# A change to a kernel

A Trainium2 kernel in raw Bass. Each change is traced through the code before it is run; then its result is given, and at the end why.

## The inputs

From the reference program:

~~~python
kernel_name = 'mk_early_fusion_embed_d1_tok_img768_r4_3b362c'
~~~

The reference program's inputs, by name, type and shape:

~~~text
x: float32 [8, 3, 128, 128]
x_txt: int32 [8, 128]
itok_BS_0_4999: int32 [8, 128]
mask_BS_i0_1: int32 [8, 128]
pos_BS: int32 [8, 128]
L0_tok_patch_w: float32 [192, 3, 16, 16]
L0_tok_patch_b: float32 [192]
L0_tok_ln_g: float32 [192]
L0_tok_ln_b: float32 [192]
L0_tok_qkv_w: float32 [192, 576]
L0_tok_qkv_b: float32 [576]
L0_tok_proj_w: float32 [192, 192]
L0_tok_proj_b: float32 [192]
L0_tok_ff1_w: float32 [192, 768]
L0_tok_ff1_b: float32 [768]
L0_tok_ff2_w: float32 [768, 192]
L0_tok_ff2_b: float32 [192]
L0_txt_word_table: float32 [30522, 192]
L0_txt_domain_table: float32 [1250, 128]
L0_txt_pos_table: float32 [128, 192]
L0_txt_type_table: float32 [2, 192]
L0_txt_proj_w: float32 [192, 128]
L0_txt_proj_b: float32 [192]
L0_txt_ln_gamma: float32 [192]
L0_txt_ln_beta: float32 [192]
L0_attn_ln1_g: float32 [192]
L0_attn_ln1_b: float32 [192]
L0_attn_attn_qkv_w: float32 [192, 576]
L0_attn_attn_qkv_b: float32 [576]
L0_attn_attn_proj_w: float32 [192, 192]
L0_attn_attn_proj_b: float32 [192]
L0_attn_ssm_qkv_w: float32 [192, 576]
L0_attn_ssm_qkv_b: float32 [576]
L0_attn_ssm_out_w: float32 [192, 192]
L0_attn_ssm_out_b: float32 [192]
L0_attn_ssm_ln_g: float32 [192]
L0_attn_ssm_ln_b: float32 [192]
L0_attn_out_w: float32 [192, 192]
L0_attn_out_b: float32 [192]
L0_attn_mlp_w1: float32 [192, 768]
L0_attn_mlp_b1: float32 [768]
L0_attn_mlp_w2: float32 [768, 192]
L0_attn_mlp_b2: float32 [192]
L0_attn_lnm_g: float32 [192]
L0_attn_lnm_b: float32 [192]
L0_ffn_gate_w: float32 [16, 192]
L0_ffn_shared_wg: float32 [2, 192, 768]
L0_ffn_shared_wu: float32 [2, 192, 768]
L0_ffn_shared_wd: float32 [2, 768, 192]
L0_ffn_wg: float32 [16, 192, 768]
L0_ffn_wu: float32 [16, 192, 768]
L0_ffn_wd: float32 [16, 768, 192]
~~~

## The kernel

This version passes the check below. Parts that the changes do not touch are left out, as marked.

~~~python
import numpy as np
import concourse.bass as bass
from concourse import mybir
from contextlib import ExitStack
F32 = mybir.dt.float32
I32 = mybir.dt.int32
U32 = mybir.dt.uint32
ALU = mybir.AluOpType
ACT = mybir.ActivationFunctionType
AX = mybir.AxisListType
B = 8
IMG = 64
TXT = 128
L = IMG + TXT
D = 192
KC = 2
DC = D // KC
FF = 768
FM = FF // 128
NH, DH = 12, 16
HG = NH // 4
NI = B * IMG
IT = NI // 128
PAIRS = B // 2
PT = 2 * L
TP = PT // 128
NT = PAIRS * TP
NTOK = B * L
QC = L // 2
E_R, E_S = 16, 2
NE = E_R + E_S
TOPK = 2
RT = (TOPK * NTOK + E_R * 127) // 128
NEG = -10000.0
WINDOW = 64
# ... lines 36 to 41 stand in the diff
                  ("tok_k_b", HG), ("tok_proj_b", KC), ("ln1_g", KC), ("ln1_b", KC), ("q_b", HG), ("k_b", HG),
                  ("q2_b", HG), ("k2_b", HG), ("attn_proj_b", KC), ("ssm_ln_g", KC), ("ssm_ln_b", KC),
                  ("lnm_g", KC), ("lnm_b", KC), ("mlp_b1", FM)]:
# ... lines 45 to 54 left out
def build(nc, a, out):
    ctx = ExitStack()
    with ctx:
        def sb(name, shape, dt=F32):
            return ctx.enter_context(nc.sbuf_tensor(name, shape, dt))
        def sem(name):
            return ctx.enter_context(nc.semaphore(name))
        ident = sb("ident", [128, 128])
        ones = sb("ones", [1, 512])
# ... lines 64 to 68 left out
        w_qk = sb("w_qk", [DC, 4, KC, HG * 128])
        w_v = sb("w_v", [DC, KC, 2 * D])
# ... lines 71 to 76 left out
        w_m1 = sb("w_m1", [DC, KC, FF])
        w_m2 = sb("w_m2", [128, FM, D])
        w_gate = sb("w_gate", [DC, KC, E_R])
        minus_half = sb("minus_half", [128, 4])
        phi_b = sb("phi_b", [128, 2 * HG])
# ... lines 82 to 90 stand in the diff
        ones_sq = sb("ones_sq", [128, 128])
# ... lines 92 to 97 stand in the diff
        PS = ctx.enter_context(nc.psum_tensor("PS", [128, 8, 512], F32))
        ld_const = sem("ld_const")
        ld_patch = sem("ld_patch")
        ld_tok = sem("ld_tok")
        ld_txt = sem("ld_txt")
        ld_attn = sem("ld_attn")
        ld_moe = sem("ld_moe")
        ld_idx = sem("ld_idx")
        gathered = [sem(f"gathered{b}") for b in range(B)]
        set_up = sem("set_up")
        vs = sem("dve_step")
        stored = sem("stored")
# ... lines 110 to 116 stand in the diff
            d_m d_cnt d_slot zeroed scattered
            e_up e_sg e_gu e_dn e_acc
            r_w0 r_w1 r_d0 r_d1 r_x0 r_x1 r_xT r_xe r_g r_sg r_u r_h r_y r_ye r_st0 r_st1 fetched0 fetched1 fetched2 final""".split()
        S = {n: sem(n) for n in names}
# ... lines 121 to 135 left out
        zA = tb("zA", [128, IT, D])
# ... lines 137 to 149 left out
        words = tb("words", [128, B, D])
# ... lines 151 to 160 left out
        x3 = sb("x3", [128, NT, D])
        w_sgu = sb("w_sgu", [DC, E_S, 2, KC, FF])
        w_sdn = sb("w_sdn", [128, E_S, FM, D])
# ... lines 164 to 176 stand in the diff
        nm = tb2("nm", [QC, 2, 2])
        pb = tb2("pb", [QC, 2, SQ + 1])
        pts = tb2("pts", [QC + 1, 2, 3 * QC])
        lin = tb2("lin", [QC, 2, L + QC])
        aoT = tb2("aoT", [128, 2, HG, PT])
        slT = tb2("slT", [DC, KC, PT])
# ... lines 183 to 189 stand in the diff
        def tb3(name, shape, dt=F32):
            return scr3.enter_context(nc.sbuf_tensor(name, shape, dt))
        lg = tb3("lg", [128, NT, E_R])
        r1 = tb3("r1", [128, 4, NT])
        mask = tb3("mask", [128, NT, E_R])
        before = tb3("before", [128, NT, E_R])
        count = tb3("count", [128, E_R])
# ... lines 197 to 219 left out
        def col(name, i=0, n=128):
            return cols[0:n, COLS[name] + i:COLS[name] + i + 1]
        def row(name, n=D):
            return rows[0:1, ROWS[name]:ROWS[name] + n]
# ... lines 224 to 241 left out
        def _(sp):
# ... lines 243 to 248 left out
            for dst, name in ((pe_tab, "pe_tab"), (w_tff1, "w_tff1"), (w_tff2, "w_tff2"), (w_tq, "w_tq"),
                              (w_tk, "w_tk"), (w_tv, "w_tv"), (w_tproj, "w_tproj")):
                sp.dma_start(dst[:, :, :], a[name]).then_inc(ld_tok, 16)
            sp.dma_start(w_qk[:, :, :, :], a["w_qk"]).then_inc(ld_attn, 16)
            for dst, name in ((rank, "rank"), (w_v, "w_v"), (w_aproj, "w_aproj"), (w_sout, "w_sout"),
                              (w_out, "w_out"), (w_m1, "w_m1"), (w_m2, "w_m2"), (w_gate, "w_gate")):
                sp.dma_start(dst[:, :, :], a[name]).then_inc(ld_attn, 16)
            sp.dma_start(causal[:, :], a["causal"]).then_inc(ld_attn, 16)
            for dst, name in ((keep, "keep"), (pick_sum, "pick_sum"), (head_rows, "head_rows")):
                sp.dma_start(dst[:, :], a[name]).then_inc(ld_attn, 16)
            for dst, name in ((earlier, "earlier"), (steps, "steps"), (tile_no, "tile_no")):
                sp.dma_start(dst[:, :], a[name]).then_inc(ld_moe, 16)
            sp.wait_ge(set_up, 3)
            sp.dma_start(x_slots.rearrange("(i p) d -> p i d", p=128),
                         zeros[:, :].rearrange("p (o d) -> p o d", o=1).broadcast_to([128, RT, D])).then_inc(S["zeroed"], 16)
            sp.wait_ge(S["h_img"], IT)
            sp.wait_ge(S["h_txt"], B)
            for e in range(E_S):
                sp.dma_start(w_sgu[:, e, 0, :, :], a["shared_wg"][e]).then_inc(ld_moe, 16)
                sp.dma_start(w_sgu[:, e, 1, :, :], a["shared_wu"][e]).then_inc(ld_moe, 16)
                sp.dma_start(w_sdn[:, e, :, :], a["shared_wd"][e]).then_inc(ld_moe, 16)
            sp.wait_ge(S["d_slot"], 1)
            sp.wait_ge(S["scattered"], 16 * TOPK * NT)
            def load(i, n, j):
                static = isinstance(i, int)
                if not static or i >= 2:
                    sp.wait_ge(S["r_u"], i - 1)
                at = slice(i, i + 1) if static else bass.ds(i, 1)
                e = sp.value_load(expert[0:1, at], min_val=0, max_val=E_R - 1)
                for k, name in enumerate(("wg", "wu")):
                    sp.dma_start(w_rgu[:, j, k, :, :], a[name][bass.ds(e, 1)].rearrange("o p c n -> p (o c) n")).then_inc(S[f"r_w{j}"], 16)
# ... lines 280 to 283 left out
            for s in range(3):
                sp.wait_ge(S["final"], 4 * (s + 1))
                for t in range(4 * s, 4 * s + 4):
                    p, t = divmod(t, TP)
                    if t == 0:
                        for k in range(2):
                            sp.dma_start(out[2 * p + k, 0:IMG, :], acc[IMG * k:IMG * k + IMG, TP * p, :]).then_inc(stored, 16)
                    else:
                        sp.dma_start(out[2 * p + t - 1, IMG:L, :], acc[:, TP * p + t, :]).then_inc(stored, 16)
            sp.wait_ge(stored, 16 * 2 * B)
        @block.gpsimd
        def _(pool):
            pool.memset(ones[:, :], 1.0).then_inc(set_up, 1)
            pool.memset(minus_half[:, :], -0.5).then_inc(set_up, 1)
# ... lines 298 to 304 stand in the diff
            for b in range(B):
                for j, (dst, table) in enumerate(((words, "word_table"), (types, "type_table"), (poss, "pos_table"),
                                                  (dom, "domain_table"))):
                    pool.indirect_dma_start(dst[:, b, :], None, a[table],
                                            bass.IndirectOffsetOnAxis(ap=ids[:, j, b:b + 1].bitcast(U32), axis=0)
                                            ).then_inc(gathered[b], 16)
                if b == 3:
                    for i in range(IT):
                        pool.wait_ge(S["a_ve"], i + 1)
                        pool.tensor_tensor(rs[:, i:i + 1], ve[:, i:i + 1], minus_half[:, 0:1], ALU.pow).then_inc(S["a_rs"], 1)
            for b in range(B):
                pool.wait_ge(gathered[b], 64)
                pool.tensor_tensor(types[:, b, :], types[:, b, :], poss[:, b, :], ALU.add).then_inc(S["t_tp"], 1)
            pool.wait_ge(ld_txt, 48)
            def text_gain(b):
                pool.wait_ge(S["t_z"], b + 1)
                pool.tensor_tensor(zT_[:, b % 2, :], zT_[:, b % 2, :], gam_txt[:, :], ALU.mult).then_inc(S["t_g"], 1)
                pool.wait_ge(S["t_g"], b + 1)
                pool.tensor_tensor(h_sb[:, IT + b, :], zT_[:, b % 2, :], bet_txt[:, :], ALU.add).then_inc(S["h_txt"], 1)
            for b in range(B):
                pool.wait_ge(S["t_ve"], b + 1)
                pool.tensor_tensor(rsT[:, b:b + 1], veT[:, b:b + 1], minus_half[:, 0:1], ALU.pow).then_inc(S["t_rs"], 1)
# ... lines 327 to 363 stand in the diff
                    bb, g = divmod(n, HG)
                    pool.wait_ge(S["b_rc"], it * (8 * HG) + (4 * n + 4))
                    o, d = (x[:, n % 2, :].rearrange("p (y s) -> p y s", y=2) for x in (o_raw, o_rec))
                    pool.tensor_tensor(aoT[:, :, g, IMG * bb:IMG * bb + IMG], o[:, :, 0:IMG], d[:, :, 0:IMG], ALU.mult)
                    pool.tensor_tensor(aoT[:, :, g, 128 + TXT * bb:128 + TXT * bb + TXT], o[:, :, IMG:L], d[:, :, IMG:L],
                                       ALU.mult).then_inc(S["b_ao"], 1)
                for u in range(2 * NH):
                    bb, h = divmod(u, NH)
                    if u >= 2:
                        pool.wait_ge(S["b_att"], it * (2 * NH) + (u - 1))
                    pool.tensor_tensor(qx[:, u % 2, :, :], qk[:, 0:3:2, h // 4, L * bb:L * bb + L],
                                       head_rows[:, h % 4:h % 4 + 1].rearrange("p (a b) -> p a b", a=1).broadcast_to([128, 2, L]),
                                       ALU.mult).then_inc(S["b_qx"], 1)
                    if u >= 12 and u % 4 == 0:
                        scale_group(u // 4 - 3)
                for n in range(2 * HG - 3, 2 * HG):
# ... lines 380 to 391 stand in the diff
                for k in range(TOPK):
                    pool.indirect_dma_start(x_slots, bass.IndirectOffsetOnAxis(ap=slot[:, k, t:t + 1].bitcast(U32), axis=0),
                                            x3[:, t, :], None).then_inc(S["scattered"], 16)
            def store(i, n, j):
                pool.wait_ge(S["r_ye"], i + 3)
                at = slice(i, i + 1) if isinstance(i, int) else bass.ds(i, 1)
                pool.dma_start(y_tiles[at].rearrange("o p d -> p o d"), ys[:, j:j + 1, :]).then_inc(S[f"r_st{j}"], 16)
# ... lines 399 to 407 left out
        def _(act):
            act.wait_ge(ld_const, 48)
            act.wait_ge(S["a_zT"], IT)
            for c in range(KC):
                act.activation(xT[:, c, :], PS[0:DC, 4 + c, :], ACT.Identity, bias=col("tok_ln_b", c, DC),
                               scale=col("tok_ln_g", c, DC)).then_inc(S["a_xg"], 1)
# ... lines 414 to 418 left out
            def gelu_tanh(base):
                for m in range(FM):
                    bank = m % 4 if base == 0 else 2 + m % 4
# ... lines 422 to 441 left out
            for i in range(IT):
                act.wait_ge(S["a_sub"], i + 1)
                act.activation(pA[:, i % 2, :, :], pA[:, i % 2, :, :], ACT.Exp).then_inc(S["a_exp"], 1)
# ... lines 445 to 447 left out
                act.activation(ptA[:, :, :].rearrange("p h q -> p (h q)"),
                               PS[0:IMG, 4:7, :].rearrange("p a b -> p (a b)"), ACT.Copy).then_inc(S["a_ptc"], 1)
# ... lines 450 to 484 stand in the diff
                        act.wait_ge(S["b_o"], it * (2 * NH) + (u - 1))
                    act.activation(pts[:, u % 2, :], PS[0:QC + 1, 3, 0:3 * QC], ACT.Copy).then_inc(S["b_ptc"], 1)
                def group_out(n):
# ... lines 488 to 490 left out
                    act.activation(o_raw[:, n % 2, :], PS[:, 5 + n % HG, 0:2 * L], ACT.Copy).then_inc(S["b_oc"], 1)
# ... lines 492 to 504 left out
                def gain(done, ready, dst, g_name, b_name, bank):
                    act.wait_ge(S[ready], it * TP + TP)
                    for c in range(KC):
# ... lines 508 to 519 stand in the diff
            def shared(e):
                with act.Fori(0, 3) as s:
# ... lines 522 to 553 left out
        def _(dve):
# ... lines 555 to 557 left out
            def link(ins, alone=False):
                links[0] += 1
                ins.then_inc(vs, 1)
                dve.wait_ge(vs, links[1] + links[0])
                if alone:
                    carry()
# ... lines 564 to 568 left out
            dve.tensor_scalar(phi_b[:, :], cols[:, COLS["q2_b"]:COLS["q2_b"] + 2 * HG], 1e-4, None, ALU.add)
# ... lines 570 to 607 left out
            def less_maximum(i):
                dve.wait_ge(S["a_s"], i + 1)
                sc = PS[:, 0:4, 0:HG * IMG].rearrange("p r (g k) -> p r g k", k=IMG)
                link(dve.reduce_max(mxA[:, :].rearrange("p (r g) -> p r g", r=4), sc, AX.X))
                if i >= 2:
                    dve.wait_ge(S["a_pT"], i - 1)
# ... lines 614 to 624 stand in the diff
                    dve.wait_ge(S["a_on"], i)
                link(dve.reciprocal(rcA[:, :].rearrange("p (h o) -> p h o", o=1), o[:, :, DH:DH + 1]))
                dve.tensor_tensor(oA[:, i, :, :], o[:, :, 0:DH],
                                  rcA[:, :].rearrange("p (h o) -> p h o", o=1).broadcast_to([128, NH, DH]), ALU.mult
                                  ).then_inc(S["a_on"], 1)
            for c in range(KC):
                dve.wait_ge(S["a_pj"], c + 1)
                dve.scalar_tensor_tensor(y1T[:, c, :], PS[0:DC, c, :], col("tok_proj_b", c, DC), xT[:, c, :],
                                         ALU.add, ALU.add).then_inc(S["a_x1"], 1)
            def norm(src, dst, v, r, done, n, arrive=None):
                for t in range(TP):
                    if arrive is not None:
                        link(arrive(t), True)
                    ins = dve.bn_stats(st[:, t, :], src(t))
                link(ins, True)
                for t in range(TP):
                    ins = dve.bn_aggr(mv[:, t, :], st[:, t, :])
                link(ins)
                dve.tensor_scalar(ve[:, 0:TP], mv[:, 0:TP, 1], 1e-5, None, ALU.add).then_inc(S[v], 1)
                dve.wait_ge(S[r], n + 1)
# ... lines 645 to 670 stand in the diff
                        dve.wait_ge(S["b_dn"], it * (2 * HG) + (n + 1))
                        if n >= 2:
                            dve.wait_ge(S["b_ao"], it * (2 * HG) + (n - 1))
                    at = slice(QC * quarter, QC * quarter + QC)
                    dve.reciprocal(o_rec[:, n % 2, at], PS[:, 4, at]).then_inc(S["b_rc"], 1)
                for u in range(2 * NH):
                    dve.wait_ge(S["b_s"], it * (2 * NH) + (u + 1))
# ... lines 678 to 693 left out
                dve.wait_ge(S["c_so"], it * TP + TP)
                dve.wait_ge(S["c_x3c"], it + 1)
                norm(lambda t: PS[:, t, 0:D], lambda t: z[:, t, :], "c_ve1", "c_rs1", "c_z1", it)
                for c in range(KC):
                    dve.wait_ge(S["c_pj"], it * KC + (c + 1))
# ... lines 699 to 715 stand in the diff
            dve.wait_ge(S["c_lg"], 1)
            def over(v):
                return v.rearrange("p (t o) -> p t o", o=1).broadcast_to([128, NT, E_R])
            logits = PS[:, 2, 0:NT * E_R].rearrange("p (t e) -> p t e", e=E_R)
            link(dve.reduce_max(r1[:, 0, :], logits, AX.X))
            dve.tensor_tensor(lg[:, :, :], logits, over(r1[:, 0, :]), ALU.subtract).then_inc(S["c_ls"], 1)
# ... lines 722 to 725 left out
            for k in range(TOPK):
                top, first, hot = r1[:, 2 + k, :], r1[:, 0, :], chosen[:, k, :, :]
# ... lines 728 to 745 left out
            for t in range(NT):
                dst = before[:, t + 1, :] if t + 1 < NT else count[:, :]
# ... lines 748 to 782 left out
            def routed_sum(s):
                dve.wait_ge(S[f"fetched{s}"], 16 * TOPK * 4)
                dve.wait_ge(S["e_acc"], 4 + NT + 4 * (s + 1))
                for t in range(4 * s, 4 * s + 4):
                    for k in range(TOPK):
                        ins = dve.scalar_tensor_tensor(acc[:, t, :], yg[k][:, t, :], weight[:, k, t:t + 1], acc[:, t, :],
# ... lines 789 to 803 left out
        def _(pe):
            def accumulate(dst, pairs):
                for k, (lhs, rhs) in enumerate(pairs):
                    mm = pe.matmul(dst, lhs, rhs, start=(k == 0), stop=(k == len(pairs) - 1))
                return mm
# ... lines 809 to 864 left out
            def img_scores(i):
                if i >= 1:
                    pe.wait_ge(S["a_sub"], i)
                for w in range(2):
                    at = 128 * i + IMG * w
                    for r in range(4):
                        for g in range(HG):
                            mm = pe.matmul(PS[IMG * w:IMG * w + IMG, r, IMG * g:IMG * g + IMG],
# ... lines 873 to 875 left out
            def img_turn_outputs(i):
                pe.wait_ge(S["a_on"], i + 1)
                for c in range(KC):
                    mm = pe.transpose(PS[0:DC, 7, 256 + 128 * c:384 + 128 * c],
# ... lines 880 to 885 left out
            for i in range(IT):
# ... lines 887 to 891 left out
                for k in range(NH):
                    mm = pe.transpose(PS[0:IMG, 4 + k // 4, 128 * (k % 4):128 * (k % 4) + 128], pA[:, i % 2, k, :],
# ... lines 894 to 899 left out
                for w in range(2):
                    for k in range(NH):
                        h = 4 * (k % HG) + k // HG
                        mm = pe.matmul(PS[IMG * w:IMG * w + IMG, 7, (DH + 1) * h:(DH + 1) * (h + 1)],
                                       ptA[:, k, IMG * w:IMG * w + IMG], tv[:, 2 * i + w, h, :], start=True, stop=True)
                mm.then_inc(S["a_o"], 1)
            img_turn_outputs(IT - 1)
            pe.wait_ge(S["a_at"], IT)
            for c in range(KC):
# ... lines 909 to 915 stand in the diff
                    pe.wait_ge(S["h_img"], i - 1)
                at = slice(128 * i, 128 * i + 128)
                dst = PS[:, 6 + i % 2, :]
                for k, (lhs, rhs) in enumerate([(h1T[:, m, at], w_tff2[:, m, :]) for m in range(FM)]
                                               + [(ones[:, 0:128], row("tok_ff2_b"))]):
                    pe.matmul(dst[:, 0:D], lhs, rhs, start=(k == 0), stop=False)
# ... lines 922 to 929 stand in the diff
                        pe.wait_ge(S[ready], it * TP + (t + 1))
# ... lines 931 to 965 stand in the diff
                    pe.wait_ge(S["b_qx"], it * (2 * NH) + (u + 1))
                    if u >= 2:
                        pe.wait_ge(S["b_cp"], it * (2 * NH) + (u - 1))
                    for q, at, k, n in ((1, 0, QC, QC), (1, QC, 0, QC + 1), (0, Q0, 0, QC)):
                        mm = pe.matmul(PS[0:QC, u % 2, at:at + n], qx[:, u % 2, 0, QC * q:QC * q + QC],
                                       qk[:, 1, g, seq + k:seq + k + n], start=True, stop=True)
                    mm.then_inc(S["b_s"], 1)
                    if u >= 1:
                        pe.wait_ge(S["b_lin"], it * (2 * NH) + u)
                    for k in range(2):
                        mm = pe.matmul(PS[0:QC, 2, L * k:L * k + L - QC * k], qk[:, 3, g, seq + QC * k:seq + QC * k + QC],
                                       qx[:, u % 2, 1, QC * k:L], start=True, stop=True)
                    mm.then_inc(S["b_att"], 1)
                def turn(u):
# ... lines 980 to 982 left out
                    for at, src in ((0, Q0), (QC, QC), (2 * QC, 0)):
                        mm = pe.transpose(PS[0:QC + 1, 3, at:at + QC], pb[:, u % 2, src:src + QC + 1], ident[0:QC, 0:QC])
                    mm.then_inc(S["b_pT"], 1)
                def values(u):
                    bb, h = divmod(u, NH)
# ... lines 988 to 995 left out
                    for k in range(2):
                        mm = pe.matmul(o[:, L + QC * k:2 * L], va[0:QC, 2 * bb + k, 1, h, :], lin[:, u % 2, L * k:L * k + L - QC * k],
# ... lines 998 to 1017 left out
                tiles = [slice(128 * t, 128 * t + 128) for t in range(TP)]
                pe.wait_ge(S["b_ao"], it * (2 * HG) + 2 * HG)
                for t in range(TP):
                    accumulate(PS[:, t, 0:D], [(aoT[:, 1, g, tiles[t]], w_sout[:, g, :]) for g in range(HG)]
                               + [(ones[:, 0:128], row("ssm_out_b"))]).then_inc(S["c_so"], 1)
                for c in range(KC):
# ... lines 1024 to 1045 stand in the diff
                                [(x3T[:, c, 128 * t:128 * t + 128], w_gate[:, c, :]) for c in range(KC)])
            mm.then_inc(S["c_lg"], 1)
            pe.wait_ge(ld_moe, 16 * (3 + 3 * E_S))
# ... lines 1049 to 1053 left out
            def shared(e):
                with pe.Fori(0, 3) as s:
                    x = x3T[:, :, bass.ds(s * 512, 512)]
                    for m in range(FM):
                        n = e * 3 * FM + m
                        pe.wait_ge(S["e_gu"], s * FM + (n + 1))
                        for k in range(2):
                            mm = accumulate(PS[:, 2 * k + m % 2, :],
# ... lines 1062 to 1071 left out
            def turn_tokens(n, j):
                pe.wait_ge(S[f"r_x{j}"], n * 16 + 16)
                for c in range(KC):
                    mm = pe.transpose(PS[0:DC, 6 + j, 128 * c:128 * c + 128], xs[:, j, DC * c:DC * c + DC], ident[:, :])
# ... lines 1076 to 1083 left out
            def up(i, n, j):
# ... lines 1085 to 1087 left out
                for k, (done, read) in enumerate((("r_g", "r_sg"), ("r_u", "r_h"))):
                    if not static or i >= 1:
                        pe.wait_ge(S[read], i)
                    for m in range(FM):
                        mm = accumulate(PS[:, 2 * k + m // 4, 128 * (m % 4):128 * (m % 4) + 128],
                                        [(w_rgu[:, j, k, c, 128 * m:128 * m + 128], xt[:, j, c, :]) for c in range(KC)])
                    mm.then_inc(S[done], 1)
                if not static or i + 1 < RT:
                    turn_tokens(n + j, 1 - j)
                if not static or i >= 1:
                    down(i - 1, n - 1 + j, 1 - j)
# ... lines 1099 to 1105 stand in the diff
        return np.ascontiguousarray(w.reshape(-1, p, w.shape[-1]).transpose(1, 0, 2))
    def spread(w):
        o = np.zeros(w.shape[:-1] + (NH, 32), f)
        o[..., :DH] = w.reshape(w.shape[:-1] + (NH, DH))
# ... lines 1110 to 1187 left out
~~~

## The check

Each version is built for the chip and then run in the instruction-level simulator with its race detector on. The run must end, and the outputs must be finite and agree with the reference within bounds. A version can fail by a data race, a semaphore race, a deadlock, NaN or inf, wrong values, a read of memory that it has not written, or a refusal by the build. The simulator fills memory that was never written with NaN and refuses most reads of bytes that still belong to an earlier tile.

## Change 1, to the kernel above

~~~diff
--- before.py
+++ after.py
@@ -36,6 +36,8 @@
 SQ = 3 * QC + 1
 Q0 = 2 * QC + 1
 HS = 32
+PROJECTIONS = ((2, 0, 3), (3, 0, 2), (2, 1, 3), (3, 1, 7), (0, 0, 6), (1, 0, 3), (0, 1, 7), (2, 2, 3), (3, 2, 7),
+               (1, 1, 2), (0, 2, 3), (1, 2, 7))
 COLS = {}
 _c = 0
 for _name, _n in [("tok_ln_g", KC), ("tok_ln_b", KC), ("tok_ff1_b", FM), ("tok_ff2_b", KC), ("tok_q_b", HG),
@@ -82,9 +84,9 @@
         zeros = sb("zeros", [128, D])
         carrier = sb("carrier", [128, 1])
         carrier_p = sb("carrier_p", [128, 1])
-        h_sb = sb("h_sb", [128, IT + B + 2, D])
+        h_sb = sb("h_sb", [128, IT + B, D])
         acc = sb("acc", [128, NT, D])
-        x3T = sb("x3T", [DC, KC, NTOK])
+        x3T = sb("x3T", [DC, KC, NTOK + PT])
         chosen = sb("chosen", [128, TOPK, NT, E_R])
         weight = sb("weight", [128, TOPK, NT])
         earlier = sb("earlier", [128, 128])
@@ -92,6 +94,10 @@
         steps = sb("steps", [128, NT])
         tile_no = sb("tile_no", [1, RT])
         st = sb("st", [128, TP, 6])
+        st_in = sb("st_in", [128, IT + B, 6])
+        mv_in = sb("mv_in", [128, IT + B, 2])
+        ve_in = sb("ve_in", [128, IT + B])
+        rs_in = sb("rs_in", [128, IT + B])
         mv = sb("mv", [128, 4, 2])
         ve = sb("ve", [128, 4])
         rs = sb("rs", [128, 4])
@@ -110,7 +116,7 @@
         names = """patch_mm a_ve a_rs a_z a_zT a_xg a_x a_ff1 a_h a_ff2 a_y a_mm a_q a_k a_vmm a_v a_s a_sub a_exp
             a_pT a_ptc a_o a_on a_oT a_at a_pj a_x1 a_hmm h_img
             t_tp t_dT t_dc t_pm t_ve t_rs t_z t_g h_txt
-            b_hp b_ve1 b_rs1 b_x b_ve2 b_rs2 b_z b_zT b_xn b_mm b_q b_k b_r b_e b_clip b_phi b_vmm b_v b_vs b_vc b_s b_att
+            p_ve1 p_rs1 p_x p_ve2 p_rs2 p_z p_zT p_xn b_xc b_mm b_q b_k b_r b_e b_clip b_phi b_vmm b_v b_vs b_vc b_s b_att
             b_cp b_nm b_ex b_pT b_ptc b_qx b_lin b_o b_oc b_dn b_rc b_ao
             c_so c_ve1 c_rs1 c_z1 c_z1T c_sl c_pj c_u c_mm c_x2 c_ve2 c_rs2 c_z2 c_z2T c_m c_ff1 c_h c_ff2 c_hx c_h2
             c_ve3 c_rs3 c_x3 c_x3T c_x3s c_lg c_ls c_ex c_cw c_x3c
@@ -164,13 +170,12 @@
         scr2 = ExitStack()
         def tb2(name, shape, dt=F32):
             return scr2.enter_context(nc.sbuf_tensor(name, shape, dt))
-        hp = tb2("hp", [128, TP, D])
-        xl = tb2("xl", [128, TP, D])
         z = tb2("z", [128, TP, D])
         xnT = tb2("xnT", [DC, KC, PT])
         qk = tb2("qk", [128, 4, HG, PT])
         hT = tb2("hT", [128, FM, PT])
-        o_raw, o_rec, ee = hT[:, 0:2, :], hT[:, 2:4, :], hT[:, 4:6, :]
+        o_raw, o_rec = hT[:, 0:2, :], hT[:, 2:4, :]
+        ee = tb2("ee", [128, 2, PT])
         va = tb2("va", [QC + 1, 4, 2, NH, HS])
         qx = tb2("qx", [128, 2, 2, L])
         sm = tb2("sm", [QC, 2, SQ + 1])
@@ -183,7 +188,6 @@
         uT = slT
         x2 = tb2("x2", [128, TP, D])
         hx = tb2("hx", [128, TP, D])
-        zn = tb2("zn", [128, TP, D])
         mT = tb2("mT", [DC, KC, PT])
         scr2.close()
         scr3 = ExitStack()
@@ -298,7 +302,7 @@
             pool.wait_ge(set_up, 2)
             pool.memset(zeros[:, :], 0.0)
             pool.memset(ones_sq[:, :], 1.0)
-            pool.memset(h_sb[:, IT + B:IT + B + 2, :], 0.0)
+            pool.memset(x3T[:, :, NTOK:NTOK + PT], 0.0)
             pool.memset(tv[:, :, :, DH:DH + 1], 1.0).then_inc(set_up, 1)
             pool.dma_start(ids[:, :, :], a["ids"]).then_inc(ld_idx, 16)
             pool.wait_ge(ld_idx, 16)
@@ -327,37 +331,38 @@
                 if b >= 1:
                     text_gain(b - 1)
             text_gain(B - 1)
+            for n, at in enumerate((slice(IT, IT + B), slice(0, IT))):
+                for v, r in (("p_ve1", "p_rs1"), ("p_ve2", "p_rs2")):
+                    pool.wait_ge(S[v], n + 1)
+                    pool.tensor_tensor(rs_in[:, at], ve_in[:, at], minus_half[:, 0:1].broadcast_to([128, at.stop - at.start]),
+                                       ALU.pow).then_inc(S[r], 1)
             pool.wait_ge(S["h_img"], IT)
-            pool.wait_ge(S["h_txt"], B)
-            def deviations(v, r, n):
-                pool.wait_ge(S[v], n + 1)
-                pool.tensor_tensor(rs[:, 0:TP], ve[:, 0:TP], minus_half[:, 0:TP], ALU.pow).then_inc(S[r], 1)
-            def fetch_pair(n):
-                pool.tensor_copy(hp[:, 0:1, :], h_sb[:, n:n + 1, :] if isinstance(n, int) else h_sb[:, bass.ds(n, 1), :]
-                                 ).then_inc(S["b_hp"], 1)
-                pool.tensor_copy(hp[:, 1:3, :], h_sb[:, IT:IT + 2, :] if isinstance(n, int) else h_sb[:, bass.ds(n * 2 + IT, 2), :]
-                                 ).then_inc(S["b_hp"], 1)
-                deviations("b_ve1", "b_rs1", n)
-                deviations("b_ve2", "b_rs2", n)
-            fetch_pair(0)
             pool.memset(va[:, :, :, :, DH:DH + 1], 1.0)
             pool.memset(va[:, :, :, :, DH + 1:HS], 0.0).then_inc(set_up, 1)
             pool.memset(sm[:, :, :], NEG).then_inc(set_up, 1)
             pool.memset(pb[:, :, Q0 - 1:Q0], 0.0)
             pool.memset(tiny[:, :], 1e-4).then_inc(set_up, 1)
+            pool.wait_ge(S["p_xn"], 3)
+            pool.tensor_copy(xnT[:, :, :], x3T[:, :, 0:PT]).then_inc(S["b_xc"], 1)
+            pool.wait_ge(ld_attn, 13 * 16)
+            def deviations(v, r, n):
+                pool.wait_ge(S[v], n + 1)
+                pool.tensor_tensor(rs[:, 0:TP], ve[:, 0:TP], minus_half[:, 0:TP], ALU.pow).then_inc(S[r], 1)
+            def phi(n, g):
+                for ty in (2, 3):
+                    at = n * (2 * HG) + (2 * g + ty - 1)
+                    pool.wait_ge(S["b_e"], at)
+                    pool.tensor_tensor(carrier_p[:, :], minus_half[:, 0:1], minus_half[:, 1:2], ALU.add)
+                    pool.tensor_scalar(ee[:, ty - 2, :], ee[:, ty - 2, :], 1.0, None, ALU.min).then_inc(S["b_clip"], 1)
+                    pool.wait_ge(S["b_clip"], at)
+                    pool.wait_ge(S["b_r"], at)
+                    pool.tensor_tensor(qk[:, ty, g, :], qk[:, ty, g, :], ee[:, ty - 2, :], ALU.add).then_inc(S["b_phi"], 1)
+            for g in range(HG):
+                phi(0, g)
             pool.sem_inc(S["c_x3c"], 1)
             with pool.Fori(0, PAIRS) as it:
-                pool.wait_ge(ld_attn, 13 * 16)
-                n = 0
-                for g in range(HG):
-                    for ty in (2, 3):
-                        pool.wait_ge(S["b_e"], it * (2 * HG) + (n + 1))
-                        pool.tensor_tensor(carrier_p[:, :], minus_half[:, 0:1], minus_half[:, 1:2], ALU.add)
-                        pool.tensor_scalar(ee[:, ty - 2, :], ee[:, ty - 2, :], 1.0, None, ALU.min).then_inc(S["b_clip"], 1)
-                        pool.wait_ge(S["b_clip"], it * (2 * HG) + (n + 1))
-                        pool.wait_ge(S["b_r"], it * (2 * HG) + (n + 1))
-                        pool.tensor_tensor(qk[:, ty, g, :], qk[:, ty, g, :], ee[:, ty - 2, :], ALU.add).then_inc(S["b_phi"], 1)
-                        n += 1
+                pool.wait_ge(S["b_vmm"], it * 4 + 4)
+                pool.tensor_copy(xnT[:, :, :], x3T[:, :, bass.ds(it * PT + PT, PT)]).then_inc(S["b_xc"], 1)
                 pool.wait_ge(S["b_q"], it * HG + HG)
                 pool.wait_ge(S["b_phi"], it * (2 * HG) + 2 * HG)
                 def scale_group(n):
@@ -380,12 +385,14 @@
                     scale_group(n)
                 deviations("c_ve1", "c_rs1", it)
                 deviations("c_ve2", "c_rs2", it)
-                pool.tensor_tensor(hx[:, :, :], hp[:, :, :], x2[:, :, :], ALU.add).then_inc(S["c_hx"], 1)
-                pool.wait_ge(S["c_hx"], it + 1)
-                fetch_pair(it + 1)
+                phi(it + 1, 0)
+                pool.tensor_tensor(hx[:, 0:1, :], h_sb[:, bass.ds(it, 1), :], x2[:, 0:1, :], ALU.add)
+                pool.tensor_tensor(hx[:, 1:TP, :], h_sb[:, bass.ds(it * 2 + IT, 2), :], x2[:, 1:TP, :], ALU.add).then_inc(S["c_hx"], 1)
+                phi(it + 1, 1)
                 deviations("c_ve3", "c_rs3", it)
                 pool.wait_ge(S["c_x3"], it * TP + TP)
                 pool.tensor_copy(x3[:, bass.ds(it * TP, TP), :], z[:, :, :]).then_inc(S["c_x3c"], 1)
+                phi(it + 1, 2)
             pool.wait_ge(S["d_slot"], 1)
             pool.wait_ge(S["zeroed"], 16)
             for t in range(NT):
@@ -450,35 +457,47 @@
                 if i >= 1:
                     outputs_out(i - 1)
             outputs_out(IT - 1)
+            def normalised_out(n, src, lo, hi):
+                act.wait_ge(S["p_zT"], n + 1)
+                first, count = src
+                for c in range(KC):
+                    seqs = x3T[:, c, 0:NTOK].rearrange("p (b s) -> p b s", s=L)
+                    ins = act.activation(seqs[:, first:first + count, lo:hi], PS[0:DC, c, :].rearrange("p (b s) -> p b s", b=count),
+                                         ACT.Identity, bias=col("ln1_b", c, DC), scale=col("ln1_g", c, DC))
+                ins.then_inc(S["p_xn"], 1)
+            normalised_out(0, (0, 4), IMG, L)
             gelu_tanh(FM)
+            normalised_out(1, (4, 4), IMG, L)
             for i in range(IT):
                 act.wait_ge(S["a_hmm"], i + 1)
                 act.activation(h_sb[:, i, :], PS[:, 6 + i % 2, 0:D], ACT.Copy).then_inc(S["h_img"], 1)
-            act.wait_ge(set_up, 6)
-            with act.Fori(0, PAIRS) as it:
-                act.wait_ge(S["b_zT"], it * TP + TP)
-                for c in range(KC):
-                    seq = xnT[:, c, :].rearrange("p (b s) -> p b s", b=2)
-                    for lo, hi, src in ((0, IMG, PS[0:DC, c, 0:128]), (IMG, L, PS[0:DC, c, 128:PT])):
-                        act.activation(seq[:, :, lo:hi], src.rearrange("p (b s) -> p b s", b=2), ACT.Identity,
-                                       bias=col("ln1_b", c, DC), scale=col("ln1_g", c, DC)).then_inc(S["b_xn"], 1)
-                for g in range(HG):
-                    act.wait_ge(S["b_mm"], it * (4 * HG) + (4 * g + 2))
-                    act.activation(qk[:, 1, g, :], PS[:, 1, 0:PT], ACT.Identity, bias=col("k_b", g)).then_inc(S["b_k"], 1)
-                    for ty, bias in ((2, "q2_b"), (3, "k2_b")):
-                        act.wait_ge(S["b_r"], it * (2 * HG) + (2 * g + ty - 1))
-                        if g >= 1:
-                            act.wait_ge(S["b_phi"], it * (2 * HG) + (2 * (g - 1) + ty - 1))
-                        act.activation(ee[:, ty - 2, :], PS[:, ty, 0:PT], ACT.Exp, bias=col(bias, g)).then_inc(S["b_e"], 1)
+            normalised_out(2, (0, B), 0, IMG)
+            def projection_out(n, j):
+                ty, g, bank = PROJECTIONS[j]
+                if ty == 1:
+                    act.wait_ge(S["b_mm"], n * len(PROJECTIONS) + (j + 1))
+                    act.activation(qk[:, 1, g, :], PS[:, bank, 0:PT], ACT.Identity, bias=col("k_b", g)).then_inc(S["b_k"], 1)
+                elif ty >= 2:
+                    act.wait_ge(S["b_r"], n * (2 * HG) + (2 * g + ty - 1))
+                    if g >= 1:
+                        act.wait_ge(S["b_phi"], n * (2 * HG) + (2 * (g - 1) + ty - 1))
+                    act.activation(ee[:, ty - 2, :], PS[:, bank, 0:PT], ACT.Exp, bias=col(("q2_b", "k2_b")[ty - 2], g)
+                                   ).then_inc(S["b_e"], 1)
+            def values_out(n):
                 for k in range(4):
-                    act.wait_ge(S["b_vmm"], it * 4 + (k + 1))
+                    act.wait_ge(S["b_vmm"], n * 4 + (k + 1))
                     act.activation(va[0:QC, k, :, :, 0:DH].rearrange("p t h e -> p (t h) e"),
                                    PS[0:QC, 4 + k % 2, 0:2 * D].rearrange("p (h e) -> p h e", e=DH), ACT.Copy
                                    ).then_inc(S["b_v"], 1)
                 for bb in range(2):
-                    act.wait_ge(S["b_vs"], it * 2 + (bb + 1))
+                    act.wait_ge(S["b_vs"], n * 2 + (bb + 1))
                     act.activation(va[QC:QC + 1, 2 * bb, 0, :, :].rearrange("p h e -> p (h e)"), PS[QC:QC + 1, 6 + bb, 0:NH * HS],
                                    ACT.Copy).then_inc(S["b_vc"], 1)
+            act.wait_ge(set_up, 6)
+            for j in range(len(PROJECTIONS)):
+                projection_out(0, j)
+            values_out(0)
+            with act.Fori(0, PAIRS) as it:
                 def weights_out(u):
                     act.wait_ge(S["b_pT"], it * (2 * NH) + (u + 1))
                     if u >= 2:
@@ -508,12 +527,19 @@
                         act.activation(dst[:, c, :], PS[0:DC, bank + c, 0:PT], ACT.Identity, bias=col(b_name, c, DC),
                                        scale=col(g_name, c, DC)).then_inc(S[done], 1)
                 gain("c_sl", "c_z1T", slT, "ssm_ln_g", "ssm_ln_b", 4)
+                projection_out(it + 1, 0)
+                projection_out(it + 1, 1)
                 gain("c_m", "c_z2T", mT, "lnm_g", "lnm_b", 4)
+                for j in range(2, 6):
+                    projection_out(it + 1, j)
                 for m in range(FM):
                     act.wait_ge(S["c_ff1"], it * FM + (m + 1))
-                    act.activation(hT[:, m, :], PS[:, m % 4, 0:PT], ACT.Gelu, bias=col("mlp_b1", m)).then_inc(S["c_h"], 1)
+                    act.activation(hT[:, m, :], PS[:, m % 3, 0:PT], ACT.Gelu, bias=col("mlp_b1", m)).then_inc(S["c_h"], 1)
                 act.wait_ge(S["c_x3T"], it * TP + TP)
                 act.activation(x3T[:, :, bass.ds(it * PT, PT)], PS[0:DC, 0:KC, 0:PT], ACT.Copy).then_inc(S["c_x3s"], 1)
+                for j in range(6, len(PROJECTIONS)):
+                    projection_out(it + 1, j)
+                values_out(it + 1)
             act.wait_ge(S["c_ls"], 1)
             act.activation(lg[:, :, :], lg[:, :, :], ACT.Exp).then_inc(S["c_ex"], 1)
             act.wait_ge(S["c_cw"], 1)
@@ -614,11 +640,43 @@
                 dve.tensor_tensor(pA[:, i % 2, :, :].rearrange("p (r g) k -> p r g k", r=4), sc,
                                   mxA[:, :].rearrange("p (r g o) -> p r g o", r=4, o=1).broadcast_to([128, 4, HG, IMG]),
                                   ALU.subtract).then_inc(S["a_sub"], 1)
+            def tile_of(t):
+                return TP * t if t < IT else TP * ((t - IT) // 2) + 1 + (t - IT) % 2
+            def z_in(t):
+                return zA[:, t, :] if t < IT else words[:, t - IT, :]
+            def norm_statistics(src, tiles, done):
+                for t in tiles:
+                    ins = dve.bn_stats(st_in[:, t, :], src(t))
+                link(ins)
+                for t in tiles:
+                    ins = dve.bn_aggr(mv_in[:, t, :], st_in[:, t, :])
+                link(ins)
+                at = slice(tiles[0], tiles[-1] + 1)
+                dve.tensor_scalar(ve_in[:, at], mv_in[:, at, 1], 1e-5, None, ALU.add).then_inc(S[done], 1)
+            def norm_apply(src, dst, tiles, n, ready, done):
+                dve.wait_ge(S[ready], n + 1)
+                for t in tiles:
+                    dve.tensor_scalar(dst(t), src(t), mv_in[:, t, 0:1], rs_in[:, t:t + 1], ALU.subtract, ALU.mult
+                                      ).then_inc(S[done], 1)
+            def in_h(t):
+                return h_sb[:, t, :]
+            def in_acc(t):
+                return acc[:, tile_of(t), :]
+            text_tiles, image_tiles = range(IT, IT + B), range(IT)
             less_maximum(0)
             for i in range(IT):
                 if i + 1 < IT:
                     dve.wait_ge(S["a_sub"], i + 1)
                     less_maximum(i + 1)
+                if i == 0:
+                    dve.wait_ge(S["h_txt"], B)
+                    norm_statistics(in_h, text_tiles, "p_ve1")
+                elif i == 1:
+                    norm_apply(in_h, in_acc, text_tiles, 0, "p_rs1", "p_x")
+                    dve.wait_ge(S["p_x"], B)
+                    norm_statistics(in_acc, text_tiles, "p_ve2")
+                elif i == 2:
+                    norm_apply(in_acc, z_in, text_tiles, 0, "p_rs2", "p_z")
                 dve.wait_ge(S["a_o"], i + 1)
                 o = PS[:, 7, 0:NH * (DH + 1)].rearrange("p (h e) -> p h e", e=DH + 1)
                 if i >= 1:
@@ -645,26 +703,30 @@
                 for t in range(TP):
                     dve.tensor_scalar(dst(t), src(t), mv[:, t, 0:1], rs[:, t:t + 1], ALU.subtract, ALU.mult
                                       ).then_inc(S[done], 1)
-            def prepare_pair(n):
-                dve.wait_ge(S["b_hp"], n * 2 + 2)
-                norm(lambda t: hp[:, t, :], lambda t: xl[:, t, :], "b_ve1", "b_rs1", "b_x", n)
-                dve.wait_ge(S["b_x"], n * TP + TP)
-                norm(lambda t: xl[:, t, :], lambda t: zn[:, t, :], "b_ve2", "b_rs2", "b_z", n)
-            prepare_pair(0)
+            dve.wait_ge(S["h_img"], IT)
+            norm_statistics(in_h, image_tiles, "p_ve1")
+            norm_apply(in_h, in_acc, image_tiles, 1, "p_rs1", "p_x")
+            dve.wait_ge(S["p_x"], B + IT)
+            norm_statistics(in_acc, image_tiles, "p_ve2")
+            norm_apply(in_acc, z_in, image_tiles, 1, "p_rs2", "p_z")
+            def projection_out(n, j):
+                ty, g, bank = PROJECTIONS[j]
+                if ty == 1:
+                    return
+                dve.wait_ge(S["b_mm"], n * len(PROJECTIONS) + (j + 1))
+                if ty == 0:
+                    dve.tensor_scalar(qk[:, 0, g, :], PS[:, bank, 0:PT], col("q_b", g), DH ** -0.5, ALU.add, ALU.mult
+                                      ).then_inc(S["b_q"], 1)
+                else:
+                    dve.tensor_scalar(qk[:, ty, g, :], PS[:, bank, 0:PT], phi_b[:, HG * (ty - 2) + g:HG * (ty - 2) + g + 1], 1e-4,
+                                      ALU.add, ALU.max).then_inc(S["b_r"], 1)
             dve.wait_ge(set_up, 6)
             dve.wait_ge(ld_attn, 13 * 16)
+            for j in range(len(PROJECTIONS)):
+                projection_out(0, j)
             straight = links[0]
             with dve.Fori(0, PAIRS) as it:
                 links[0], links[1] = 0, it * LINKS_PER_PAIR + straight
-                for g in range(HG):
-                    dve.wait_ge(S["b_mm"], it * (4 * HG) + (4 * g + 1))
-                    dve.tensor_scalar(qk[:, 0, g, :], PS[:, 0, 0:PT], col("q_b", g), DH ** -0.5, ALU.add, ALU.mult
-                                      ).then_inc(S["b_q"], 1)
-                    for ty in (2, 3):
-                        dve.wait_ge(S["b_mm"], it * (4 * HG) + (4 * g + ty + 1))
-                        dve.tensor_scalar(qk[:, ty, g, :], PS[:, ty, 0:PT], phi_b[:, HG * (ty - 2) + g:HG * (ty - 2) + g + 1], 1e-4,
-                                          ALU.add, ALU.max
-                                          ).then_inc(S["b_r"], 1)
                 def group_reciprocals(i):
                     n, quarter = divmod(i, 4)
                     if quarter == 0:
@@ -699,17 +761,22 @@
                     dve.wait_ge(S["c_sl"], it * KC + (c + 1))
                     dve.scalar_tensor_tensor(uT[:, c, :], PS[0:DC, 6 + c, 0:PT], col("attn_proj_b", c, DC), slT[:, c, :],
                                              ALU.add, ALU.add).then_inc(S["c_u"], 1)
+                projection_out(it + 1, 0)
+                projection_out(it + 1, 1)
                 def x2_tile(t):
                     dve.wait_ge(S["c_mm"], it * TP + (t + 1))
-                    return dve.tensor_tensor(x2[:, t, :], PS[:, t, 0:D], xl[:, t, :], ALU.add)
+                    return dve.tensor_tensor(x2[:, t:t + 1, :], PS[:, t:t + 1, 0:D], acc[:, bass.ds(it * TP + t, 1), :], ALU.add)
                 norm(lambda t: x2[:, t, :], lambda t: z[:, t, :], "c_ve2", "c_rs2", "c_z2", it, x2_tile)
-                prepare_pair(it + 1)
+                for j in range(2, 7):
+                    projection_out(it + 1, j)
                 dve.wait_ge(S["c_hx"], it + 1)
                 def h2_tile(t):
                     dve.wait_ge(S["c_ff2"], it * TP + (t + 1))
                     return dve.tensor_tensor(acc[:, bass.ds(it * TP + t, 1), :], PS[:, 4 + t:5 + t, 0:D], hx[:, t:t + 1, :], ALU.add)
                 norm(lambda t: acc[:, bass.ds(it * TP + t, 1), :], lambda t: z[:, t:t + 1, :],
                      "c_ve3", "c_rs3", "c_x3", it, h2_tile)
+                for j in range(7, len(PROJECTIONS)):
+                    projection_out(it + 1, j)
                 assert links[0] == LINKS_PER_PAIR, links
             dve.wait_ge(S["c_x3c"], PAIRS + 1)
             links[0], links[1] = 0, straight + PAIRS * LINKS_PER_PAIR
@@ -909,7 +976,17 @@
                 accumulate(PS[0:DC, c, :], [(w_tproj[:, k, DC * c:DC * c + DC], aTA[:, k, :]) for k in range(KC)]
                            ).then_inc(S["a_pj"], 1)
             pe.wait_ge(S["a_x1"], KC)
+            def turn_text(n):
+                pe.wait_ge(S["p_z"], 4 * n + 4)
+                if n >= 1:
+                    pe.wait_ge(S["p_xn"], n)
+                for c in range(KC):
+                    for b in range(4 * n, 4 * n + 4):
+                        mm = pe.transpose(PS[0:DC, c, 128 * (b % 4):128 * (b % 4) + 128], words[:, b, DC * c:DC * c + DC], ident[:, :])
+                mm.then_inc(S["p_zT"], 1)
+            turn_text(0)
             tok_up(y1T, FM, 2)
+            turn_text(1)
             pe.wait_ge(S["a_h"], 2 * FM)
             for i in range(IT):
                 if i >= 2:
@@ -922,8 +999,47 @@
                 for c in range(KC):
                     mm = pe.matmul(dst[:, DC * c:DC * c + DC], y1T[:, c, at], ident[0:DC, 0:DC], start=False, stop=(c == KC - 1))
                 mm.then_inc(S["a_hmm"], 1)
+            pe.wait_ge(S["p_z"], B + IT)
+            pe.wait_ge(S["p_xn"], 2)
+            for c in range(KC):
+                for i in range(IT):
+                    mm = pe.transpose(PS[0:DC, c, 128 * i:128 * i + 128], zA[:, i, DC * c:DC * c + DC], ident[:, :])
+            mm.then_inc(S["p_zT"], 1)
+            def project(n, j):
+                ty, g, bank = PROJECTIONS[j]
+                for i in range(j):
+                    if PROJECTIONS[i][2] == bank:
+                        read = i
+                if bank in [x[2] for x in PROJECTIONS[:j]]:
+                    used_by(n, read)
+                accumulate(PS[:, bank, 0:PT], [(w_qk[:, ty, c, 128 * g:128 * g + 128], xnT[:, c, :]) for c in range(KC)]
+                           ).then_inc(S["b_mm"], 1)
+            def used_by(n, j):
+                ty, g, _ = PROJECTIONS[j]
+                if ty <= 1:
+                    pe.wait_ge(S[("b_q", "b_k")[ty]], n * HG + (g + 1))
+                else:
+                    pe.wait_ge(S["b_e"], n * (2 * HG) + (2 * g + ty - 1))
+            def project_values(n):
+                for k in range(4):
+                    if k >= 2:
+                        pe.wait_ge(S["b_v"], n * 4 + (k - 1))
+                    accumulate(PS[0:QC, 4 + k % 2, 0:2 * D],
+                               [(xnT[:, c, QC * k:QC * k + QC], w_v[:, c, :]) for c in range(KC)]
+                               + [(ones[:, 0:QC], row("v_b", 2 * D))]).then_inc(S["b_vmm"], 1)
+                pe.wait_ge(S["b_v"], n * 4 + 4)
+                for j in (9, 10, 11):
+                    used_by(n, j)
+                for bb in range(2):
+                    pe.matmul(PS[QC:QC + 1, 6 + bb, 0:NH * HS], ones_sq[0:QC, 0:1],
+                              va[0:QC, 2 * bb + 1, 0, :, :].rearrange("p h e -> p (h e)"), start=True, stop=True
+                              ).then_inc(S["b_vs"], 1)
             pe.wait_ge(set_up, 6)
             pe.wait_ge(ld_attn, 13 * 16)
+            pe.wait_ge(S["b_xc"], 1)
+            for j in range(len(PROJECTIONS)):
+                project(0, j)
+            project_values(0)
             with pe.Fori(0, PAIRS) as it:
                 def turned(z, ready, done, bank):
                     for t in range(TP):
@@ -931,35 +1047,7 @@
                         for c in range(KC):
                             mm = pe.transpose(PS[0:DC, bank + c, 128 * t:128 * t + 128], z(t)[:, DC * c:DC * c + DC], ident[:, :])
                         mm.then_inc(S[done], 1)
-                turned(lambda t: zn[:, t, :], "b_z", "b_zT", 0)
-                pe.wait_ge(S["b_xn"], it * 4 + 4)
-                for g in range(HG):
-                    for ty in range(4):
-                        if g >= 1:
-                            if ty == 0:
-                                pe.wait_ge(S["b_q"], it * HG + g)
-                            elif ty == 1:
-                                pe.wait_ge(S["b_k"], it * HG + g)
-                            else:
-                                pe.wait_ge(S["b_e"], it * (2 * HG) + (2 * g + ty - 3))
-                                pe.wait_ge(S["b_r"], it * (2 * HG) + (2 * g + ty - 3))
-                        accumulate(PS[:, ty, 0:PT], [(w_qk[:, ty, c, 128 * g:128 * g + 128], xnT[:, c, :]) for c in range(KC)]
-                                   ).then_inc(S["b_mm"], 1)
-                for k in range(4):
-                    if k >= 2:
-                        pe.wait_ge(S["b_v"], it * 4 + (k - 1))
-                    accumulate(PS[0:QC, 4 + k % 2, 0:2 * D],
-                               [(xnT[:, c, QC * k:QC * k + QC], w_v[:, c, :]) for c in range(KC)]
-                               + [(ones[:, 0:QC], row("v_b", 2 * D))]).then_inc(S["b_vmm"], 1)
-                pe.wait_ge(S["b_q"], it * HG + HG)
-                pe.wait_ge(S["b_k"], it * HG + HG)
-                pe.wait_ge(S["b_e"], it * (2 * HG) + 2 * HG)
                 pe.wait_ge(S["b_phi"], it * (2 * HG) + 2 * HG)
-                pe.wait_ge(S["b_v"], it * 4 + 4)
-                for bb in range(2):
-                    pe.matmul(PS[QC:QC + 1, 6 + bb, 0:NH * HS], ones_sq[0:QC, 0:1],
-                              va[0:QC, 2 * bb + 1, 0, :, :].rearrange("p h e -> p (h e)"), start=True, stop=True
-                              ).then_inc(S["b_vs"], 1)
                 def scores(u):
                     bb, h = divmod(u, NH)
                     g, seq = h // 4, L * bb
@@ -1024,22 +1112,39 @@
                     accumulate(PS[0:DC, 6 + c, 0:PT], [(w_aproj[:, g, DC * c:DC * c + DC], aoT[:, 0, g, :]) for g in range(HG)]
                                ).then_inc(S["c_pj"], 1)
                 turned(lambda t: z[:, t, :], "c_z1", "c_z1T", 4)
+                pe.wait_ge(S["b_xc"], it + 2)
+                project(it + 1, 0)
+                project(it + 1, 1)
                 pe.wait_ge(S["c_u"], it * KC + KC)
                 for t in range(TP):
+                    if t == 2:
+                        used_by(it + 1, 1)
                     accumulate(PS[:, t, 0:D], [(uT[:, c, tiles[t]], w_out[:, c, :]) for c in range(KC)]
                                + [(ones[:, 0:128], row("out_b"))]).then_inc(S["c_mm"], 1)
+                project(it + 1, 2)
+                project(it + 1, 3)
                 turned(lambda t: z[:, t, :], "c_z2", "c_z2T", 4)
+                project(it + 1, 4)
+                project(it + 1, 5)
                 pe.wait_ge(S["c_m"], it * KC + KC)
                 for m in range(FM):
-                    if m >= 4:
-                        pe.wait_ge(S["c_h"], it * FM + (m - 3))
-                    accumulate(PS[:, m % 4, 0:PT], [(w_m1[:, c, 128 * m:128 * m + 128], mT[:, c, :]) for c in range(KC)]
+                    if m >= 3:
+                        pe.wait_ge(S["c_h"], it * FM + (m - 2))
+                    accumulate(PS[:, m % 3, 0:PT], [(w_m1[:, c, 128 * m:128 * m + 128], mT[:, c, :]) for c in range(KC)]
                                ).then_inc(S["c_ff1"], 1)
+                project(it + 1, 6)
                 pe.wait_ge(S["c_h"], it * FM + FM)
                 for t in range(TP):
+                    if t == 2:
+                        used_by(it + 1, 4)
                     accumulate(PS[:, 4 + t, 0:D], [(hT[:, m, tiles[t]], w_m2[:, m, :]) for m in range(FM)]
                                + [(ones[:, 0:128], row("mlp_b2"))]).then_inc(S["c_ff2"], 1)
+                project(it + 1, 7)
+                project(it + 1, 8)
                 turned(lambda t: z[:, t, :], "c_x3", "c_x3T", 0)
+                for j in range(9, len(PROJECTIONS)):
+                    project(it + 1, j)
+                project_values(it + 1)
                 pe.wait_ge(S["c_x3s"], it + 1)
             for t in range(NT):
                 mm = accumulate(PS[:, 2, E_R * t:E_R * t + E_R],
@@ -1099,7 +1204,7 @@
             in_order(up)(pe, 1, 2)
             down(RT - 1, (RT - 1) // 2, (RT - 1) % 2)
             shared(1)
-LINKS_PER_PAIR = 16
+LINKS_PER_PAIR = 12
 def layout(i):
     f = np.float32
     def chunks(w, p):
~~~

### Trace

1. The diff, in order.
- `PROJECTIONS`: twelve (type, group, bank) entries on banks 2, 3, 6, 7.
- `h_sb` loses two tiles. `x3T` grows by PT. `st_in`, `mv_in`, `ve_in`, `rs_in` are new.
- Semaphores: `b_hp b_ve1 ... b_xn` go, `p_*` and `b_xc` come.
- scr2: `hp`, `xl`, `zn` go, and `ee` becomes its own buffer, which shifts `va` and later tensors.
- Pool: memset of the `x3T` tail, input deviations, `xnT` copy, `phi` hoisted, `hx` read from `h_sb`.
- ACT: `normalised_out`, `projection_out`, `values_out`; FF1 banks `m % 3`.
- DVE: input norms into `acc`, `zA`, `words`; projections split over the pair; `x2_tile` reads `acc`.
- PE: `turn_text`, image transposes, `project`, `used_by`, `project_values`.
- `LINKS_PER_PAIR` 16 to 12.

2. Does every projection count match? Order is (2,0),(3,0),(2,1),(3,1),(0,0),(1,0),(0,1),(2,2),(3,2),(1,1),(0,2),(1,2). `b_r` and `b_e` number `2*g+ty-1`: 1 to 6 in issue order. `b_q` reaches 1, 2, 3 at j=4, 6, 10 and `b_k` at j=5, 9, 11. `b_mm` is `n*12+j+1`. All agree on the first trip, on pair 2 and on the extra pair n=4.

3. Bank reuse inside a pair. `project(it+1,0)` takes bank 3 after the head transposes. `project(it+1,1)` takes bank 2, whose `c_so` data DVE reads for `c_z1`; `turned(... "c_z1" ...)` waits for 3 tiles first. The out projection at t=2 takes bank 2 after `used_by(it+1, 1)`, which is `b_e` 2, and ACT's Exp itself waited on `b_r` 2, so both readers are finished. j=2 (bank 3) waits for `b_e` 1. j=3 and j=4 (banks 7, 6) follow the wait on `c_u`. j=5 waits for `b_e` 3 and j=6 for `b_e` 4. FF2 at t=2 takes bank 6 after `used_by(it+1, 4)`. j=7 waits for `b_k` 1, j=8 for `b_q` 2, j=9 for `b_e` 2, j=10 for `b_e` 5 and j=11 for `b_e` 6. FF1 on banks 0 to 2: m=3 waits `c_h` 1, m=5 waits `c_h` 3. Each closes.

4. `project_values` uses banks 4 and 5, read by `h2_tile` before `c_x3`, which `turned` has awaited. The column sums on banks 6 and 7 follow `used_by` for 9, 10, 11. Scores of the next pair use banks 0 and 1 after `c_x3s`. Closed.

5. Can the engines wait in a circle? Pool gives `c_rs2`, then `phi(it+1, 0)` needs `b_e` 1 and 2, which ACT issues before `gain("c_m", ...)`. `c_hx` precedes `phi(it+1, 1)`. DVE needs j=6 before it waits for `c_hx`; PE issues j=6 after FF1, whose gelus depend only on ACT's j=2..5, needing `b_phi` 1 and 2 and `b_r` 3, 4. Pool's `c_rs3` follows `phi(it+1, 1)`, needing `b_e` 3 and 4, issued before the gelus. No circle.

6. `xnT` copy: pool waits `b_vmm` at `it*4+4`, after the last matmul reading `xnT`. The source at it=3 is 1536 to 1920, the zeroed tail of `x3T` (size 1920). PE waits `b_xc` at it+2. ACT overwrites `x3T` columns `it*PT` only after the copy for pair it. `h_sb` reads stop at tile 3 and at 4+6+1=11, inside 12. Closed.

7. Layout of the input transposes. Text tile b goes to column `128*(b%4)` and to sequence b, positions 64 to 191. Images use eight 64-column blocks in a full 512-column bank, which fits one bank. `tile_of` gives 3t for images and 3*(k//2)+1+k%2 for text, as `acc[it*TP+t]` expects. Values agree. Links: two norms without `arrive` at two links each leave, so 16-4=12.

8. Lifetimes of `zA` and `words`. Both come from `tb`, the first-stage scratch. `x3`, `w_sgu` and `w_sdn` are declared after that scratch, and scr2 after them. SP holds the shared weights back with `sp.wait_ge(S["h_img"], IT)` and `sp.wait_ge(S["h_txt"], B)`; no input from those stages is needed by such a load, so the waits serve to retire the first-stage bytes beneath the destinations. Pool likewise writes `va`, `sm`, `pb` after `h_img`.

9. After the change, which first-stage bytes live past `h_img` = 4? `words`: PE's `turn_text(1)` precedes the `a_hmm` matmuls, so `h_img` 4 covers its reads. `zA`: DVE does `dve.wait_ge(S["h_img"], IT)`, then writes `zA[:, t, :]` in the last `norm_apply`, and PE transposes `zA` after `p_z` 12. So `zA` is written and read strictly after the event on which SP starts `w_sgu`/`w_sdn` and pool starts the `va` memsets. Nothing makes SP or those memsets wait on `p_z`, `p_zT` or `p_xn`; pool's `p_xn` wait comes after the memsets.

10. Do the bytes meet? From the scratch base, `x3` is 12*192*4 = 9216 bytes, `w_sgu` 24576 (to 33792), `w_sdn` 9216 (to 43008). The declarations before `zA` are left out. If the first-stage weights stand there, `w_tff1`, `w_tff2`, `w_tq`, `w_tk`, `w_tv` and `w_tproj` alone are about 20 KB, and patch data adds more, which puts `zA` (3072 bytes) inside 9216 to 43008. Exact placement is not settled by printed lines; the first 9216 bytes or a place past 43008 and before `va` would escape.

11. A DMA writing those bytes is unordered with DVE's write and PE's read of `zA`. No wait orders them here.

12. A second loose end: after the loop DVE waits `c_lg` and `c_x3c`, but pool increments `c_x3c` before `phi(it + 1, 2)`, and PE's path to `c_lg` waits for `b_e` 6, not `b_phi`. Pool may still write `qk[:, 3, 2, :]` while DVE writes scr3 tensors. The printed small ones total about 2.5 KB and `qk` starts 5376 bytes in, so the visible ones miss it; the rest are left out.

13. Space: persistent growth is about 2 KB and scr2 shrinks by 3840 bytes. The total cannot be formed.

14. Weighing: counts, banks, values and progress close. The open fault is `zA`, kept alive beyond the `h_img` gate on which the shared-weight loads and the pool memsets depend. The expected failure is an unordered DMA write against DVE or PE access of those bytes. A pass would need `zA` to lie outside the overlays.

Verdict before the run: it fails with a data race (chance of passing: 27 in 100).

### Result

The version failed with a data race.

~~~text
RaceCondition: Single-core race (core 0)
WRITE(zA) without proper synchronization with prior op WRITE(w_sdn) that updates ld_moe to 144, but this WRITE only waited on ld_moe >= 0. The prior op is SDMA packets on HWDGE queue of SP (qSPDynamicHW) engines 0,1,2,3,4,5,6,7,8,9,10,11,12,13,14,15 (#37 on engine 0).
Prior Instruction I-92 :  SP DMACopy out=[dt.float32@w_sdn_set+1152:[[2304, 128], [1, 1152]]] in=[dt.float32@in_shared_wd_set+147456:[[1152, 128], [1, 1152]]] queue=qSPDynamicHW mode=Copy oob_is_err=True cce_op=AluOpType.bypass single_packet=False ant_dge_precooked=True  update:S[ld_moe]+=16
Current Instruction I-1948 : DVE TensorScalarPtr wait:S[p_rs2]>=2 out=[dt.float32@zA_set:[[768, 128], [1, 192]]] in=[dt.float32@acc_set:[[2304, 128], [1, 192]], dt.float32@mv_in_set:[[24, 128], [1, 1]], dt.float32@rs_in_set:[[12, 128], [1, 1]]] op0=AluOpType.subtract reverse0=False op1=AluOpType.mult reverse1=False apply_transpose=False is_tensor_scalar_addr=False is_scalar_tensor_tensor=False is_tensor_tensor_scan=False negate_second_output=False  update:S[p_z]++1
~~~

## Trying a fix

Steps 8 to 11 hold: `ld_moe` 144 is the ninth load, `w_sdn` for e=1, against the `zA` write after `p_rs2` 2. SP must await `p_zT` 3, and pool `p_xn` 3 before its memsets. Step 12's tail needs `b_phi` 30 on DVE.

~~~diff
--- before.py
+++ after.py
@@ -268,4 +268,5 @@
             sp.wait_ge(S["h_img"], IT)
             sp.wait_ge(S["h_txt"], B)
+            sp.wait_ge(S["p_zT"], 3)
             for e in range(E_S):
                 sp.dma_start(w_sgu[:, e, 0, :, :], a["shared_wg"][e]).then_inc(ld_moe, 16)
@@ -338,4 +339,5 @@
                                        ALU.pow).then_inc(S[r], 1)
             pool.wait_ge(S["h_img"], IT)
+            pool.wait_ge(S["p_xn"], 3)
             pool.memset(va[:, :, :, :, DH:DH + 1], 1.0)
             pool.memset(va[:, :, :, :, DH + 1:HS], 0.0).then_inc(set_up, 1)
@@ -343,5 +345,4 @@
             pool.memset(pb[:, :, Q0 - 1:Q0], 0.0)
             pool.memset(tiny[:, :], 1e-4).then_inc(set_up, 1)
-            pool.wait_ge(S["p_xn"], 3)
             pool.tensor_copy(xnT[:, :, :], x3T[:, :, 0:PT]).then_inc(S["b_xc"], 1)
             pool.wait_ge(ld_attn, 13 * 16)
@@ -780,4 +781,5 @@
                 assert links[0] == LINKS_PER_PAIR, links
             dve.wait_ge(S["c_x3c"], PAIRS + 1)
+            dve.wait_ge(S["b_phi"], (PAIRS + 1) * (2 * HG))
             links[0], links[1] = 0, straight + PAIRS * LINKS_PER_PAIR
             dve.wait_ge(S["c_lg"], 1)
~~~

`p_zT` reaches 3 only after PE has read all of `words` and `zA`, so the loads and memsets follow the last first-stage use. The printed waits for `set_up` 6 all stand after the work that `p_xn` 3 needs, so no circle arises. `b_phi` ends at 6 + 4*6 = 30. Sizes do not change. The remaining risk is a later fault in the loop that the early stop hid, perhaps resting on lines left out. Chance of passing: 77 in 100.

The patched version passed the check.

The run confirms the `p_zT` gate; the patched version was not run on a chip. That gate cures the fault, but the patch adds more order than needed. "pool `p_xn` 3 before its memsets" is not a must: `zA` starts below the end of `w_sdn` and holds 3072 bytes, while `va` starts 36096 bytes past that end. So the two do not overlap. The `b_phi` wait guards against left-out tensors, and no run tested it alone.

## Why change 1 failed

The deciding rule is that a load laid over scratch bytes has to be ordered after their last use, and a DMA is ordered with compute only through waits or drains and what follows from them. Before the change the `h_img` and `h_txt` gates came after the last first-stage use of these bytes, so they protected the load.

A chip could give wrong values, depending on timing: the load may overwrite `zA` before its transpose, or the `zA` write may land on shared-expert weights already loaded.

The trace in hindsight. Step 9 decided it: `zA` is written and read after the `h_img` gate that releases the weight loads.

One statement there is false: "the event on which SP starts `w_sgu`/`w_sdn` and pool starts the `va` memsets". Pool's memsets also follow its wait for `p_ve2` >= 2, which comes after `h_img` 4. In the failing version they are still not ordered with the `zA` writes.

Step 10 rested on left-out declarations; the message settles that `w_sdn` meets `zA`. That also places `zA` too low to reach `va`, so the order which the patched version adds before those memsets is not needed for `zA`.

Step 12 named a second doubt, the last `phi` against the stage-three tensors. The patched version closes it by a DVE wait on `b_phi`; whether it would have raced was not run.

To carry over. When a change gives a scratch buffer a later write or read, find every load, memset or other write laid over its bytes and check that it is ordered after the new last use, not the old one.
